# A change to a kernel

A Trainium2 kernel in raw Bass. Each change is traced through the code before it is run; then its result is given, and at the end why.

## The inputs

The reference program's inputs, by name, type and shape:

~~~text
x: float32 [32, 32, 128]
ctx_1024: float32 [32, 257, 128]
L0_xattn_wq: float32 [128, 128]
L0_xattn_bq: float32 [128]
L0_xattn_wk: float32 [128, 128]
L0_xattn_bk: float32 [128]
L0_xattn_wv: float32 [128, 128]
L0_xattn_bv: float32 [128]
L0_xattn_wo: float32 [128, 128]
L0_xattn_bo: float32 [128]
L0_attn_WA: float32 [128, 128]
L0_attn_WB: float32 [128, 128]
L0_attn_WAf: float32 [128, 128]
L0_attn_WBf: float32 [128, 128]
L0_attn_w1: float32 [1, 128]
L0_attn_w2: float32 [1, 128]
L0_attn_b: float32 [1]
L0_attn_Wc: float32 [1, 128]
L0_ffn_gate_kernel: float32 [128, 8]
L0_ffn_w0: float32 [8, 128, 512]
L0_ffn_w1: float32 [8, 128, 512]
L0_ffn_wo: float32 [8, 512, 128]
~~~

## The kernel

This version passes the check below. Parts that the changes do not touch are left out, as marked.

~~~python
from contextlib import ExitStack
import concourse.bass as bass
from concourse import mybir
F32 = mybir.dt.float32
F32R = mybir.dt.float32r
BF16 = mybir.dt.bfloat16
I32 = mybir.dt.int32
U32 = mybir.dt.uint32
ALU = mybir.AluOpType
ACT = mybir.ActivationFunctionType
AX = mybir.AxisListType
B, SQ, D = 32, 32, 128
SKV = 257
KEYS = 256
H, HD = 16, 8
G, J = 4, 4
TOK = B * SQ
NT = TOK // 128
BPT = 128 // SQ
E, F, FC = 8, 512, 4
HALF = TOK // 2
HT = NT // 2
TOPK = 2
SLOT_TILES = (TOPK * TOK + E * 127) // 128
SLOT_BUFS = 6
Y_BUFS = 4
TABLE_ROWS = TOPK * TOK
ROW = D + 2
EPS = 1e-5
Q_SCALE = float(HD) ** -0.5
W_Q, W_K, W_V, W_O, W_B, W_BF = (slice(n * D, (n + 1) * D) for n in range(6))
V_BQ, V_BK, V_BV, V_W1, V_W2, V_B = (slice(n, n + 1) for n in range(6))
KV_BUFS, CTX_BUFS = 4, 3
HEAD_GROUPS = ((0, 1), (1, 4), (4, 8))
LATE_TILES = HEAD_GROUPS[2]
def build(nc, x, ctx_keys, ctx_last, weights, vectors, rows, gate, w01, wo, out):
    with ExitStack() as stack:
        def sb(name, shape, dt=F32):
            return stack.enter_context(nc.sbuf_tensor(name, shape, dt))
        def sem(name):
            return stack.enter_context(nc.semaphore(name))
# ... lines 42 to 94 left out
        before = sb("before", [128, 128], BF16)
# ... lines 96 to 131 left out
        planes = nc.dram_tensor("planes", (TOPK * TOK, D), F32).ap()
        table = nc.dram_tensor("table", (TABLE_ROWS + 1, ROW), F32).ap()
        bank = [stack.enter_context(nc.psum_tensor(f"bank{n}", [128, 512], F32)) for n in range(8)]
# ... lines 135 to 184 left out
        def tile(t):
            return slice(t * 128, (t + 1) * 128)
        def half(n):
            return slice(n * HALF, (n + 1) * HALF)
        def half_tiles(n):
            return slice(n * HT, (n + 1) * HT)
        def half_batches(n):
            return slice(n * B // 2, (n + 1) * B // 2)
        def mixed(n, t):
            return bank[(6, 4)[n] + t // 2][:, (D + 1) * (t % 2):(D + 1) * (t % 2 + 1)]
        def y_stores(s):
            return 16 * (s // Y_BUFS + 1)
        def late_step(b):
            i = LATE_TILES[0] + (b - 1) // 2
            if b < 1 or i >= LATE_TILES[1]:
                return None, None
            return ("turn", "queries")[(b - 1) % 2], i
        def slot_loads(s):
            return 16 * (s // SLOT_BUFS + 1)
# ... lines 204 to 243 left out
        def _(pool):
            steps = [0]
            def own(ins):
                steps[0] += 1
                ins.then_inc(pool_step, 1)
                pool.wait_ge(pool_step, steps[0])
            def inverse_roots(nth):
                pool.wait_ge(var_ready, 2 * nth - 1)
                first = slice(0, HT)
                own(pool.tensor_tensor(rstd[:, first], var_eps[:, first], minus_half[:, first], ALU.pow))
                pool.tensor_tensor(shift[:], minus_mean[:], rstd[:, first], ALU.mult).then_inc(shift_ready, 1)
                pool.wait_ge(var_ready, 2 * nth)
                second = slice(HT, NT)
                pool.tensor_tensor(rstd[:, second], var_eps[:, second], minus_half[:, second], ALU.pow
                                   ).then_inc(rstd_ready, 1)
            def head_inverse_roots(n):
                pool.wait_ge(head_var, n + 1)
                t = slice(*HEAD_GROUPS[n])
                if n == 2:
                    pool.tensor_tensor(rstd[:, t], var_eps[:, t], minus_half[:, t], ALU.pow).then_inc(head_rstd, 1)
                else:
                    own(pool.tensor_tensor(rstd[:, t], var_eps[:, t], minus_half[:, t], ALU.pow))
                    pool.tensor_tensor(shift[:, t], minus_mean[:, t], rstd[:, t], ALU.mult).then_inc(head_shift, 1)
# ... lines 267 to 278 left out
            pool.wait_ge(vec_in, 16)
            pool.tensor_scalar(kv_bias[:, 0, :], kv_bias[:, 0, :], vec_sb[:, V_BK], None, ALU.add).then_inc(kv_bias_ready, 1)
            def expert_constants():
                own(pool.memset(head_rows[:], 1.0))
# ... lines 283 to 309 left out
            def side_constants():
                pool.wait_ge(vec_in, 16)
                for m in range(2):
                    pool.tensor_copy(turn_gate[m][:, 0:D], ident[:])
                    pool.tensor_copy(turn_gate[m][:, D:D + 1], vec_sb[:, (V_W1, V_W2)[m]])
                pool.memset(turn_gate[2][:, D:D + 1], 0.0)
                pool.tensor_scalar(turn_gate[2][:, 0:D], ident[:], -1.0, None, ALU.mult).then_inc(turn_gate_ready, 1)
                pool.wait_ge(row_in, 16)
                for n in range(2):
                    pool.wait_ge(x_in[n], 16)
                pool.tensor_tensor(x1_tok[:], x_tok[:], row_sb[:, 0, :].unsqueeze(1).to_broadcast([128, NT, D]),
                                   ALU.add).then_inc(xbo_ready, 1)
            def last_key(b):
                if b >= KV_BUFS:
                    pool.wait_ge(scores_done, G * (b - KV_BUFS + 1))
                pool.tensor_copy(kv_sb[b % KV_BUFS][:, 0, KEYS:SKV], k_last[:, b:b + 1]).then_inc(k_last_ready, 1)
            def queries(i):
                if i >= 2:
                    pool.wait_ge(scores_done, G * BPT * (i - 1))
                if i < LATE_TILES[0]:
                    pool.wait_ge(head_q_ready, 1)
                else:
                    pool.wait_ge(late_q_ready, i - LATE_TILES[0] + 1)
                shape = [128, BPT, J, SQ]
                pool.tensor_tensor(qbd_sb[i % 2][:],
                                   q_ft[:, tile(i)].rearrange("p (k q) -> p k q", q=SQ).unsqueeze(2).to_broadcast(shape),
                                   head_mask[:].unsqueeze(1).unsqueeze(3).to_broadcast(shape), ALU.mult
                                   ).then_inc(qbd_ready, 1)
            def keep_last(b):
                pool.wait_ge(probs_ready, G * (b + 1))
                pool.tensor_copy(sum_last[:, 1, b, :], p_sb[b % 2][:, :, KEYS]).then_inc(last_kept, 1)
            def add_heads(b):
                pool.wait_ge(o_masked_ready, b + 1)
                m, h = o_masked[b % 2], o_half[b % 2]
                pool.tensor_tensor(h[:], m[:, 0:2, :], m[:, 2:4, :], ALU.add).then_inc(o_half_ready, 1)
                pool.wait_ge(o_half_ready, b + 1)
                pool.tensor_tensor(o_ft[:, SQ * b:SQ * (b + 1)], h[:, 0, :], h[:, 1, :], ALU.add).then_inc(o_added, 1)
            def spread_scales(i):
                pool.wait_ge(scales_ready, i + 1)
                if i >= 1:
                    pool.wait_ge(spread_done, i)
                shape = [128, 2 * BPT * G, SQ]
                pool.tensor_tensor(scale_rows[:].rearrange("p s k g q -> p (s k g) q"),
                                   scales[:].rearrange("p s n -> p (s n)").unsqueeze(2).to_broadcast(shape),
                                   query_ident[:].unsqueeze(1).to_broadcast(shape), ALU.mult).then_inc(scale_rows_ready, 1)
# ... lines 355 to 360 left out
            for b in range(B + 2):
                if b + 2 < B:
                    last_key(b + 2)
                if 1 <= b <= B:
                    keep_last(b - 1)
                if b % BPT == 1 and b + BPT < B:
                    queries(b // BPT + 1)
                if b >= 2:
                    add_heads(b - 2)
                if b % BPT == 1 and b > BPT:
                    spread_scales(b // BPT - 1)
                if b == 4:
# ... lines 373 to 388 left out
            def gather(s):
                pool.indirect_dma_start(slot_sb[s % SLOT_BUFS][:], None, table,
                                        bass.IndirectOffsetOnAxis(slot_row[:, s:s + 1], 0)
                                        ).then_inc(slot_in[s % SLOT_BUFS], 16)
# ... lines 393 to 403 left out
            for s in range(SLOT_TILES):
                pool.wait_ge(y_ready, s + 1)
                pool.indirect_dma_start(
                    planes, bass.IndirectOffsetOnAxis(y_row[s % Y_BUFS][:], 0), y_sb[s % Y_BUFS][:], None,
                    bounds_check=last_row, oob_is_err=False).then_inc(y_stored[s % Y_BUFS], 16)
                if s + SLOT_BUFS < SLOT_TILES:
# ... lines 410 to 414 left out
            def normalise(nth, src, dst):
                act.wait_ge(shift_ready, nth)
                for t in range(HT):
                    last = act.activation(dst[:, t, :], src[:, t, :], ACT.Identity, scale=rstd[:, t:t + 1],
                                          bias=shift[:, t:t + 1])
                last.then_inc(normed[0], 1)
            def features(nth, src_bank):
                act.wait_ge(norm_turned, 2 * nth - 1)
                act.activation(norm_ft[:, half(0)], src_bank[:], ACT.Copy).then_inc(norm_ft_ready[0], 1)
# ... lines 424 to 428 left out
            def head_normalise(n):
                act.wait_ge(head_shift, n + 1)
                for t in range(*HEAD_GROUPS[n]):
                    last = act.activation(norm_tok[:, t, :], x_tok[:, t, :], ACT.Identity, scale=rstd[:, t:t + 1],
                                          bias=shift[:, t:t + 1])
                last.then_inc(head_normed[n], 1)
            def head_features(n, src):
                act.wait_ge(head_turned, n + 1)
                t = slice(128 * HEAD_GROUPS[n][0], 128 * HEAD_GROUPS[n][1])
                act.activation(norm_ft[:, t], src, ACT.Copy).then_inc(head_ft_ready, 1)
# ... lines 439 to 444 left out
            def softmax(b):
                if b >= 2:
                    act.wait_ge(pt_done, 2 * (b - 1))
                    act.wait_ge(last_kept, b - 1)
                for g in range(G):
                    act.wait_ge(max_ready, G * b + g + 1)
                    act.activation(p_sb[b % 2][:, g, :], s_bank[g][:, 0:SKV], ACT.Exp, bias=neg_max[b % 2][:, g:g + 1],
                                   accum_out=sum_last[:, 0, b, g:g + 1]).then_inc(probs_ready, 1)
            def turned(b):
                for t in range(2):
                    act.wait_ge(pt_done, 2 * b + t + 1)
                    if b >= 2:
                        act.wait_ge(pv_done, b - 1)
                    act.activation(pt_sb[b % 2][:, t, :], pt_bank[t][:], ACT.Copy).then_inc((pt0_ready, pt1_ready)[t], 1)
# ... lines 459 to 486 left out
            def slot_features(s):
                act.wait_ge(slot_turned, s + 1)
                if s >= 2:
                    act.wait_ge(up_half_done, s - 1)
                act.activation(slot_ft[s % 2][:], bank[7][:, 0:128], ACT.Copy).then_inc(slot_ft_ready, 1)
            def gate_weights(s):
                expert = act.value_load(tile_expert[0:1, s:s + 1], min_val=0, max_val=E - 1)
                if s >= 2:
                    act.wait_ge(gate_half_done, s - 1)
                act.activation(w01_now[s % 2][:, 0, :], w01_sb[:, bass.ds(expert, 1), 0, :].rearrange("p e f -> p (e f)"),
                               ACT.Copy).then_inc(gate_w_ready, 1)
# ... lines 498 to 511 left out
        def _(pe):
            def keep_clock_up(products, free_bank):
                for _ in range(products):
                    pe.matmul(free_bank[:], ident[:], w_sb[:, 0:512], start=True, stop=True)
            def turn(nth, n, src, dst):
                pe.wait_ge(normed[n], nth)
                for t in range(HT):
                    last = pe.transpose(dst[:, tile(t)], src[:, HT * n + t, :], ident[:])
                last.then_inc(norm_turned, 1)
            def keep_warm(products):
                for _ in range(products):
                    pe.matmul(bank[3][:, 0:128], ident[:], ident[:], start=True, stop=True)
            def head_turn(n, dst):
                pe.wait_ge(head_normed[n], 1)
                first = HEAD_GROUPS[n][0]
                for t in range(*HEAD_GROUPS[n]):
                    last = pe.transpose(dst[:, tile(t - first)], norm_tok[:, t, :], ident[:])
                last.then_inc(head_turned, 1)
            def head_queries(n, dst):
                pe.wait_ge(head_ft_ready, n + 1)
                t = slice(128 * HEAD_GROUPS[n][0], 128 * HEAD_GROUPS[n][1])
                pe.matmul(dst, w_sb[:, W_Q], norm_ft[:, t], start=True, stop=True).then_inc(head_q_done, 1)
            def keys_values(b):
                if b >= 1:
                    pe.wait_ge(kv_ready, b)
                i, k = b // BPT, b % BPT
                if b == 0:
                    pe.wait_ge(ctx_first_in, 16)
                else:
                    pe.wait_ge(ctx_in[i % CTX_BUFS], 16 * (i // CTX_BUFS + 1))
                ctx = ctx_sb[i % CTX_BUFS]
                pe.matmul(kv_bank[:, 0:KEYS], w_sb[:, W_K], ctx[:, k, :], start=True, stop=True)
                for t in range(2):
                    last = pe.matmul(kv_bank[:, KEYS + 128 * t:KEYS + 128 * (t + 1)], ctx[:, k, tile(t)],
                                     w_sb[:, W_V], start=True, stop=True)
                last.then_inc(kv_done, 1)
            def scores(b):
                pe.wait_ge(kv_ready, b + 1)
                pe.wait_ge(k_last_ready, b + 1)
                if b < BPT:
                    pe.wait_ge(first_q_ready, b + 1)
                else:
                    pe.wait_ge(qbd_ready, b // BPT)
                for g in range(G):
# ... lines 556 to 560 left out
            def turn_probs(b):
                pe.wait_ge(probs_ready, G * (b + 1))
                for t in range(2):
                    if b >= 1:
                        pe.wait_ge((pt0_ready, pt1_ready)[t], b)
                    for g in range(G):
                        last = pe.transpose(pt_bank[t][:, tile(g)], p_sb[b % 2][:, g, tile(t)], ident[:])
                    last.then_inc(pt_done, 1)
            def spread(i):
                pe.wait_ge(scale_rows_ready, i + 1)
                for g in range(G):
                    last = pe.matmul(o_bank[SQ * g:SQ * (g + 1), 128:128 + 2 * 128], head_rows[:].rearrange("p j d -> p (j d)"),
                                     scale_rows[:, :, :, g, :], start=True, stop=True)
                last.then_inc(spread_done, 1)
            def weigh_values(b):
                pe.wait_ge(pt0_ready, b + 1)
                pe.wait_ge(pt1_ready, b + 1)
                if b == 0:
                    pe.wait_ge(head_q_ready, 1)
                else:
                    pe.wait_ge(o_masked_ready, b)
                if b > BPT and b % BPT == 1:
                    pe.wait_ge(spread_read, b // BPT)
                step, i = late_step(b)
# ... lines 585 to 595 left out
                last.then_inc(pv_done, 1)
                if b >= BPT and b % BPT == 0:
                    spread(b // BPT - 1)
            pe.wait_ge(consts_ready, 1)
            keep_warm(10)
            head_turn(0, pt_bank[0])
            pe.wait_ge(w_in, 16)
            pe.wait_ge(last_in, 16)
            pe.matmul(s_bank[0][:, 0:B], w_sb[:, W_K], last_sb[:], start=True, stop=True)
            pe.matmul(s_bank[0][:, B:2 * B], w_sb[:, W_V], last_sb[:], start=True, stop=True).then_inc(kl_done, 1)
            keys_values(0)
            head_queries(0, pt_bank[1][:, 0:128])
            keep_warm(2)
            pe.wait_ge(kl_ready, 1)
            scores(0)
            keys_values(1)
            head_turn(1, o_bank)
            for b in range(B):
                if b + 1 < B:
                    scores(b + 1)
                if b + 2 < B:
                    keys_values(b + 2)
                turn_probs(b)
                if b >= 1:
                    weigh_values(b - 1)
                else:
                    head_queries(1, o_bank[:, 0:384])
            weigh_values(B - 1)
            def output_product(n):
                pe.wait_ge(att_ready, HT * (n + 1))
                for t in range(HT):
                    last = pe.matmul(bank[2 + n][:, tile(t)], att_ft[:, tile(HT * n + t)], w_sb[:, W_O],
                                     start=True, stop=True)
                last.then_inc(wo_done, 1)
            output_product(0)
            pe.wait_ge(o_masked_ready, B)
            spread(NT - 1)
            output_product(1)
            keep_clock_up(3, bank[6])
            for n in range(2):
                turn(1, n, norm_tok, bank[4 + n])
            for n in range(2):
                pe.wait_ge(norm_ft_ready[n], 1)
                for m in range(2):
                    pe.matmul(bank[2 * m + n][:], w_sb[:, (W_B, W_BF)[m]], norm_ft[:, half(n)],
                              start=True, stop=True).then_inc(mix_done, 1)
            pe.wait_ge(turn_gate_ready, 1)
            for n in range(2):
                pe.wait_ge(xf_ready, n + 1)
                pe.wait_ge(xb_ready, n + 1)
                pe.wait_ge(edges_ready, n + 1)
                for t in range(HT):
                    b = slice(BPT * (HT * n + t), BPT * (HT * n + t + 1))
                    tokens = (xf_ft[:, b, :].rearrange("p b q -> p (b q)"), xb_ft[:, b, :].rearrange("p b q -> p (b q)"),
                              norm_ft[:, tile(HT * n + t)])
                    for m in range(3):
                        last = pe.matmul(mixed(n, t), tokens[m], turn_gate[m][:], start=(m == 0), stop=(m == 2))
                last.then_inc(mix_turned, 1)
            pe.wait_ge(gate_in, 16)
            keep_clock_up(5, bank[3])
            for n in range(2):
                turn(2, n, rows_tok[:, :, 0, 0:D], bank[n])
            for n in range(2):
                pe.wait_ge(norm_ft_ready[n], 2)
                for t in range(HT):
                    last = pe.matmul(bank[2 + n][:, E * t:E * (t + 1)], norm_ft[:, tile(HT * n + t)], gate_sb[:],
                                     start=True, stop=True)
                last.then_inc(logits_done, 1)
            pe.wait_ge(chosen_ready, 1)
            pe.wait_ge(consts_ready, 10)
            for t in range(NT):
                last = pe.matmul(bank[7][:, 128:128 + E], ones[:], chosen[:, t, :], start=(t == 0),
                                 stop=(t == NT - 1))
            last.then_inc(ranks_done, 1)
            pe.matmul(bank[6][:, 0:NT * E], before[:], chosen[:].rearrange("p t e -> p (t e)"),
                      start=True, stop=False, skip_group_check=True)
            for t in range(1, NT):
                last = pe.matmul(bank[6][:, t * E:NT * E], ones[:],
                                 chosen[:, 0:NT - t, :].rearrange("p t e -> p (t e)"),
                                 start=False, stop=(t == NT - 1), skip_group_check=True)
            last.then_inc(ranks_done, 1)
            pe.wait_ge(row_in_tile_ready, 2)
            for n in range(TOPK * NT):
                if n % NT == 0:
                    pe.wait_ge(at_slot_ready, n // NT + 1)
                for part in range(2):
                    last = pe.matmul(bank[5][:, 0:SLOT_TILES], at_slot[:, n, :], row_in_tile[:, part, n, :],
                                     start=(n == 0 and part == 0), stop=(n == TOPK * NT - 1 and part == 1))
            last.then_inc(slot_row_done, 1)
            def turn_slots(s):
                pe.wait_ge(slot_in[s % SLOT_BUFS], slot_loads(s))
                if s >= 1:
                    pe.wait_ge(slot_ft_ready, s)
                pe.transpose(bank[7][:, 0:128], slot_sb[s % SLOT_BUFS][:, 0:D], ident[:]).then_inc(slot_turned, 1)
            def half_hidden(s, m):
                if m == 0:
                    pe.wait_ge(slot_ft_ready, s + 1)
                pe.wait_ge((gate_w_ready, up_w_ready)[m], s + 1)
                if s >= 2:
                    pe.wait_ge((silu_ready, hid_ready)[m], s - 1)
                for c in range(FC):
                    last = pe.matmul(bank[2 * m + s % 2][:, tile(c)], w01_now[s % 2][:, m, tile(c)], slot_ft[s % 2][:],
                                     start=True, stop=True)
                last.then_inc((gate_half_done, up_half_done)[m], 1)
            def project(s):
                pe.wait_ge(hid_ready, s + 1)
                if s >= 1:
                    pe.wait_ge(y_ready, s)
                for c in range(FC):
                    last = pe.matmul(bank[5][:, 0:D], hid_ft[s % 2][:, c, :],
                                     wo_sb[:, bass.ds(expert[s], 1), c, :].rearrange("p e d -> p (e d)"),
                                     start=(c == 0), stop=(c == FC - 1))
                last.then_inc(y_done, 1)
            pe.wait_ge(tile_expert_ready, 1)
            pe.wait_ge(expert_in, 32 * E)
            expert = {}
            def load_expert(s):
                expert[s] = pe.value_load(tile_expert[0:1, s:s + 1], min_val=0, max_val=E - 1)
            load_expert(0)
            turn_slots(0)
            for s in range(SLOT_TILES):
                half_hidden(s, 0)
                if s + 1 < SLOT_TILES:
                    load_expert(s + 1)
                if s + 1 < SLOT_TILES:
                    turn_slots(s + 1)
                half_hidden(s, 1)
                if s >= 1:
                    project(s - 1)
            project(SLOT_TILES - 1)
        @block.vector
        def _(dve):
            steps = [0]
            def own(ins):
                steps[0] += 1
                ins.then_inc(dve_step, 1)
                dve.wait_ge(dve_step, steps[0])
            def statistics(n, src):
                for t in range(HT * n, HT * (n + 1)):
                    last = dve.bn_stats(stats[:, t, :], src[:, t, :])
                own(last)
                for t in range(HT * n, HT * (n + 1)):
                    last = dve.bn_aggr(mean_var[:, t, :], stats[:, t, :])
                own(last)
                if n == 0:
                    dve.tensor_scalar(minus_mean[:], mean_var[:, 0:HT, 0], -1.0, None, ALU.mult)
                dve.tensor_scalar(var_eps[:, half_tiles(n)], mean_var[:, half_tiles(n), 1], EPS, None, ALU.add
                                  ).then_inc(var_ready, 1)
            def normalise(nth, src, dst):
                dve.wait_ge(rstd_ready, nth)
                for t in range(HT, NT):
                    last = dve.tensor_scalar(dst[:, t, :], src[:, t, :], mean_var[:, t, 0:1],
                                             rstd[:, t:t + 1], ALU.subtract, ALU.mult)
                last.then_inc(normed[1], 1)
            def features(nth, src_bank):
                dve.wait_ge(norm_turned, 2 * nth)
                dve.tensor_copy(norm_ft[:, half(1)], src_bank[:]).then_inc(norm_ft_ready[1], 1)
            def head_statistics(n):
                dve.wait_ge(x_in[min(n, 1)], 16)
                group = range(*HEAD_GROUPS[n])
                for t in group:
                    last = dve.bn_stats(stats[:, t, :], x_tok[:, t, :])
                own(last)
                for t in group:
                    last = dve.bn_aggr(mean_var[:, t, :], stats[:, t, :])
                own(last)
                t = slice(*HEAD_GROUPS[n])
                if n < 2:
                    dve.tensor_scalar(minus_mean[:, t], mean_var[:, t, 0], -1.0, None, ALU.mult)
                dve.tensor_scalar(var_eps[:, t], mean_var[:, t, 1], EPS, None, ALU.add).then_inc(head_var, 1)
            def head_normalise(n):
                dve.wait_ge(head_rstd, 1)
                for t in range(*HEAD_GROUPS[n]):
                    last = dve.tensor_scalar(norm_tok[:, t, :], x_tok[:, t, :], mean_var[:, t, 0:1],
                                             rstd[:, t:t + 1], ALU.subtract, ALU.mult)
                last.then_inc(head_normed[n], 1)
            def first_queries():
                dve.wait_ge(vec_in, 16)
                dve.wait_ge(masks_ready, 3)
                dve.wait_ge(head_q_done, 1)
                shape = [128, J, SQ]
                for k in range(BPT):
                    dve.scalar_tensor_tensor(
                        out=qbd_sb[0][:, k, :, :], in0=pt_bank[1][:, SQ * k:SQ * (k + 1)].unsqueeze(1).to_broadcast(shape),
                        scalar=vec_sb[:, V_BQ], in1=scaled_mask[:].unsqueeze(2).to_broadcast(shape),
                        op0=ALU.add, op1=ALU.mult).then_inc(first_q_ready, 1)
            def head_query_rows():
                dve.wait_ge(head_q_done, 2)
                dve.tensor_scalar(q_ft[:, 128:512], o_bank[:, 0:384], vec_sb[:, V_BQ], Q_SCALE, ALU.add, ALU.mult
                                  ).then_inc(head_q_ready, 1)
            head_statistics(0)
            head_statistics(1)
            dve.wait_ge(blocks_ready, 1)
            dve.tensor_reduce(head_mask[:], head_block[:].rearrange("p (g j) -> p j g", j=J), AX.X, ALU.add
                              ).then_inc(masks_ready, 1)
            dve.wait_ge(consts_ready, 1)
            dve.tensor_reduce(query_ident[:], ident[:].rearrange("p (j q) -> p q j", q=SQ), AX.X, ALU.add
                              ).then_inc(masks_ready, 1)
            dve.wait_ge(masks_ready, 2)
            dve.tensor_scalar(scaled_mask[:], head_mask[:], Q_SCALE, None, ALU.mult).then_inc(masks_ready, 1)
            first_queries()
            head_statistics(2)
            def maxima(b):
                for g in range(G):
                    dve.wait_ge(scores_done, G * b + g + 1)
                    dve.tensor_reduce(neg_max[b % 2][:, g:g + 1], s_bank[g][:, 0:SKV], AX.X, ALU.max,
                                      negate=True).then_inc(max_ready, 1)
            def keys_values(b):
                dve.wait_ge(kv_done, b + 1)
                if b >= KV_BUFS:
                    dve.wait_ge(pv_done, b - KV_BUFS + 1)
                dve.tensor_tensor(kv_sb[b % KV_BUFS][:, :, 0:KEYS], kv_bank[:].rearrange("p (s k) -> p s k", s=2), kv_bias[:],
                                  ALU.add).then_inc(kv_ready, 1)
            def take_output(b):
                dve.wait_ge(pv_done, b + 1)
                if b >= BPT and b % BPT == 0:
                    dve.wait_ge(spread_done, b // BPT)
                if b >= 2:
                    dve.wait_ge(o_added, b - 1)
                step, i = late_step(b)
                if step == "turn":
                    dve.tensor_copy(norm_ft[:, tile(i)], o_bank[:, 384:512]).then_inc(late_ft_ready, 1)
                elif step == "queries":
                    dve.tensor_scalar(q_ft[:, tile(i)], o_bank[:, 384:512], vec_sb[:, V_BQ], Q_SCALE, ALU.add, ALU.mult
                                      ).then_inc(late_q_ready, 1)
                shape = [128, J, SQ]
                dve.tensor_tensor(o_masked[b % 2][:], o_bank[:, 0:128].rearrange("p (j q) -> p j q", q=SQ),
                                  head_mask[:].unsqueeze(2).to_broadcast(shape), ALU.mult).then_inc(o_masked_ready, 1)
            def scale_tile(i):
                dve.wait_ge(last_kept, BPT * (i + 1))
                if i >= 1:
                    dve.wait_ge(scale_rows_ready, i)
                own(dve.reciprocal(scales[:, 0, :], sum_last[:, 0, BPT * i:BPT * (i + 1), :].rearrange("p k g -> p (k g)")))
                dve.tensor_tensor(scales[:, 1, :], scales[:, 0, :],
                                  sum_last[:, 1, BPT * i:BPT * (i + 1), :].rearrange("p k g -> p (k g)"), ALU.mult
                                  ).then_inc(scales_ready, 1)
            def finish_tile(i):
                dve.wait_ge(spread_done, i + 1)
                dve.wait_ge(kl_ready, 1)
                shape = [128, BPT, SQ]
                dve.tensor_tensor(last_part[:].rearrange("p (k q) -> p k q", q=SQ),
                                  o_bank[:, 256:384].rearrange("p (k q) -> p k q", q=SQ),
                                  v_last[:, BPT * i:BPT * (i + 1)].unsqueeze(2).to_broadcast(shape), ALU.mult)
                dve.wait_ge(o_added, BPT * (i + 1))
                dve.tensor_tensor(keys_part[:], o_bank[:, 128:256], o_ft[:, tile(i)], ALU.mult).then_inc(spread_read, 1)
                dve.wait_ge(spread_read, i + 1)
                dve.scalar_tensor_tensor(out=att_ft[:, tile(i)], in0=last_part[:], scalar=vec_sb[:, V_BV],
                                         in1=keys_part[:], op0=ALU.add, op1=ALU.add).then_inc(att_ready, 1)
            dve.wait_ge(kv_bias_ready, 1)
            keys_values(0)
            for b in range(B + 2):
                if b < B:
                    maxima(b)
                if b + 1 < B:
                    keys_values(b + 1)
                if b == 0:
                    head_normalise(2)
                elif b == 1:
                    head_query_rows()
                if b >= BPT and b % BPT == 0:
                    scale_tile(b // BPT - 1)
                if b >= 2:
                    take_output(b - 2)
                    if b - 2 >= BPT and (b - 2) % BPT == 0:
                        finish_tile((b - 2) // BPT - 1)
            finish_tile(NT - 1)
            dve.wait_ge(xbo_ready, 1)
            for n in range(2):
                dve.wait_ge(wo_done, n + 1)
                part = x1_tok[:, half_tiles(n), :].rearrange("p t d -> p (t d)")
                own(dve.tensor_tensor(part, bank[2 + n][:], part, ALU.add))
                statistics(n, x1_tok)
            normalise(1, x1_tok, norm_tok)
            features(1, bank[5])
            for n in range(2):
                dve.wait_ge(mix_done, 2 * n + 2)
                dve.tensor_copy(xb_ft[:, half_batches(n), 0:SQ - 1],
                                bank[2 + n][:].rearrange("p (b q) -> p b q", q=SQ)[:, :, 1:SQ]).then_inc(xb_ready, 1)
            for n in range(2):
                dve.wait_ge(gamma_ready, n + 1)
                dve.wait_ge(u_x1_ready, n + 1)
                for t in range(HT):
                    last = dve.scalar_tensor_tensor(out=x2_tok[:, HT * n + t, :], in0=mixed(n, t)[:, 0:D],
                                                    scalar=gamma[:, HT * n + t:HT * n + t + 1],
                                                    in1=u_x1[:, HT * n + t, :], op0=ALU.mult, op1=ALU.add)
                last.then_inc(x2_ready, 1)
                dve.wait_ge(x2_ready, n + 1)
                statistics(n, x2_tok)
            normalise(2, x2_tok, rows_tok[:, :, 0, 0:D])
            features(2, bank[1])
            for n in range(2):
                dve.wait_ge(logits_done, n + 1)
                logits = bank[2 + n][:, 0:HT * E].rearrange("p (t e) -> p t e", e=E)
                for t in range(HT * n, HT * (n + 1)):
                    last = dve.max(top[:, t, :], logits[:, t % HT, :])
                own(last)
                dve.tensor_tensor(top_d[:, half_tiles(n)], top[:, half_tiles(n), 0], top[:, half_tiles(n), 1],
                                  ALU.subtract).then_inc(top_ready, 1)
                for t in range(HT * n, HT * (n + 1)):
                    last = dve.max_index(top_at[:, t, :], top[:, t, :], logits[:, t % HT, :])
            own(last)
            dve.wait_ge(consts_ready, 10)
            te = [128, NT, E]
            for c in range(TOPK):
                last = dve.tensor_tensor(pick[:, c, :, :], expert_no[:].unsqueeze(1).to_broadcast(te),
                                         top_at[:, :, c:c + 1].to_broadcast(te), ALU.is_equal)
            own(last)
            dve.tensor_tensor(chosen[:], pick[:, 0, :, :], pick[:, 1, :, :], ALU.add).then_inc(chosen_ready, 1)
            ee = [128, E, E]
            dve.wait_ge(ranks_done, 1)
            own(dve.tensor_tensor(square[:], bank[7][:, 128:128 + E].unsqueeze(2).to_broadcast(ee),
                                  tile_starts[:].unsqueeze(1).to_broadcast(ee), ALU.is_gt))
            own(dve.tensor_reduce(n_tiles[:], square[:], AX.X, ALU.add))
            own(dve.tensor_tensor(square[:], n_tiles[:].unsqueeze(1).to_broadcast(ee), expert_before[:], ALU.mult))
            own(dve.tensor_reduce(first_tile[:], square[:], AX.X, ALU.add))
            dve.wait_ge(ranks_done, 2)
            own(dve.scalar_tensor_tensor(out=slot[:], in0=first_tile[:].unsqueeze(1).to_broadcast(te),
                                         scalar=128.0, in1=bank[6][:, 0:NT * E].rearrange("p (t e) -> p t e", e=E),
                                         op0=ALU.mult, op1=ALU.add))
            for c in range(TOPK):
                last = dve.tensor_tensor(pick[:, c, :, :], pick[:, c, :, :], slot[:], ALU.mult)
            own(last)
            own(dve.tensor_reduce(slot_of[:], pick[:], AX.X, ALU.add))
            own(dve.tensor_copy(slot_at[:], slot_of[:]))
            dve.tensor_scalar(slot_tile[:], slot_at[:], 7, None, ALU.logical_shift_right)
            own(dve.tensor_scalar(slot_in_tile[:], slot_at[:], 127, None, ALU.bitwise_and))
            ne = [128, TOPK, NT, SLOT_TILES]
            dve.tensor_tensor(in_tile[:], slot_tile[:].unsqueeze(3).to_broadcast(ne),
                              tile_no[:].unsqueeze(1).unsqueeze(1).to_broadcast(ne), ALU.is_equal).then_inc(in_tile_ready, 1)
            for c in range(TOPK):
                shape = [128, NT, 128]
                dve.tensor_tensor(at_slot[:, NT * c:NT * (c + 1), :], slot_in_tile[:, c, :].unsqueeze(2).to_broadcast(shape),
                                  slot_nos[:].unsqueeze(1).to_broadcast(shape), ALU.is_equal).then_inc(at_slot_ready, 1)
            dve.wait_ge(slot_row_done, 1)
            dve.tensor_scalar(slot_row[:], bank[5][:, 0:SLOT_TILES], -1.0, float(TABLE_ROWS), ALU.mult, ALU.add
                              ).then_inc(slot_row_ready, 1)
            se = [1, SLOT_TILES, E]
            own(dve.tensor_tensor(end_tile[:], first_tile[:], n_tiles[:], ALU.add))
            own(dve.tensor_tensor(tile_after[:], tile_no[0:1, 0:SLOT_TILES].unsqueeze(2).to_broadcast(se),
                                  end_tile[0:1, :].unsqueeze(1).to_broadcast(se), ALU.is_ge))
            own(dve.tensor_reduce(tile_expert_f[:], tile_after[:], AX.X, ALU.add))
            dve.tensor_scalar(tile_expert[:], tile_expert_f[:], float(E - 1), None, ALU.min
                              ).then_inc(tile_expert_ready, 1)
            def keep_meta(s):
                dve.wait_ge(slot_in[s % SLOT_BUFS], slot_loads(s))
                dve.tensor_copy(slot_meta[:, s, :], slot_sb[s % SLOT_BUFS][:, D:ROW]).then_inc(meta_kept, 1)
            def up_weights(s):
                expert = dve.value_load(tile_expert[0:1, s:s + 1], min_val=0, max_val=E - 1)
                if s >= 2:
                    dve.wait_ge(up_half_done, s - 1)
                dve.tensor_copy(w01_now[s % 2][:, 1, :], w01_sb[:, bass.ds(expert, 1), 1, :].rearrange("p e f -> p (e f)")
                                ).then_inc(up_w_ready, 1)
            def weigh_output(s):
                dve.wait_ge(y_done, s + 1)
                dve.wait_ge(meta_kept, s + 1)
                if s >= Y_BUFS:
                    dve.wait_ge(y_stored[s % Y_BUFS], y_stores(s - Y_BUFS))
                dve.tensor_copy(y_row[s % Y_BUFS][:], slot_meta[:, s, 1:2])
                dve.tensor_scalar(y_sb[s % Y_BUFS][:], bank[5][:, 0:D], slot_meta[:, s, 0:1], None,
                                  ALU.mult).then_inc(y_ready, 1)
            dve.wait_ge(expert_in, 32 * E)
            dve.wait_ge(tile_expert_ready, 1)
            up_weights(0)
            keep_meta(0)
            for s in range(SLOT_TILES):
                if s + 1 < SLOT_TILES:
                    keep_meta(s + 1)
                    up_weights(s + 1)
                dve.wait_ge(silu_ready, s + 1)
                dve.wait_ge(up_half_done, s + 1)
                if s >= 2:
                    dve.wait_ge(y_done, s - 1)
                dve.tensor_tensor(hid_ft[s % 2][:].rearrange("p c r -> p (c r)"), silu_sb[s % 2][:], bank[2 + s % 2][:],
                                  ALU.mult).then_inc(hid_ready, 1)
                if s >= 1:
                    weigh_output(s - 1)
            weigh_output(SLOT_TILES - 1)
            for n in range(2):
                t = half_tiles(n)
                dve.wait_ge(plane_in[TOPK * n], 16)
                dve.tensor_tensor(planes_sb[:, 0, t, :], planes_sb[:, 0, t, :], x2_tok[:, t, :], ALU.add
                                  ).then_inc(first_added, 1)
                dve.wait_ge(first_added, n + 1)
                dve.wait_ge(plane_in[TOPK * n + 1], 16)
                dve.tensor_tensor(planes_sb[:, 1, t, :], planes_sb[:, 1, t, :], planes_sb[:, 0, t, :], ALU.add
                                  ).then_inc(sum_ready, 1)
def kernel(**inputs):
    import numpy as np
    import concourse.bacc as bacc
    from concourse.bass_utils import run_bass_kernel_spmd
    a = {name: np.asarray(value) for name, value in inputs.items()}
    ctx = a["ctx_1024"].transpose(2, 0, 1)
    arrays = {
        "x": a["x"].reshape(TOK, D),
        "ctx_keys": ctx[:, :, 0:KEYS],
        "ctx_last": ctx[:, :, KEYS],
        "weights": np.concatenate([a["L0_xattn_wq"].T, a["L0_xattn_wk"].T, a["L0_xattn_wv"].T,
                                   a["L0_xattn_wo"].T, a["L0_attn_WB"].T, a["L0_attn_WBf"].T], axis=1),
        "vectors": np.stack([a["L0_xattn_bq"], a["L0_xattn_bk"], a["L0_xattn_bv"], a["L0_attn_w1"][0], a["L0_attn_w2"][0],
                             np.broadcast_to(a["L0_attn_b"], (D,))], axis=1),
        "rows": a["L0_xattn_bo"].reshape(1, D),
        "gate": a["L0_ffn_gate_kernel"],
        "w01": np.stack([a["L0_ffn_w0"], a["L0_ffn_w1"]], axis=2),
        "wo": a["L0_ffn_wo"].reshape(E, FC, 128, D).transpose(0, 2, 1, 3),
    }
    arrays = {name: np.ascontiguousarray(value) for name, value in arrays.items()}
    nc = bacc.Bacc("TRN2", target_bir_lowering=False, num_devices=1)
    args = [nc.dram_tensor(name, v.shape, mybir.dt.from_np(v.dtype), kind="ExternalInput").ap()
            for name, v in arrays.items()]
    out = nc.dram_tensor("out", (TOK, D), F32, kind="ExternalOutput").ap()
    build(nc, *args, out)
    result = run_bass_kernel_spmd(nc, [arrays], core_ids=[0])
    return result.results[0]["out"].reshape(B, SQ, D)
~~~

## The check

Each version is built for the chip and then run in the instruction-level simulator with its race detector on. The run must end, and the outputs must be finite and agree with the reference within bounds. A version can fail by a data race, a semaphore race, a deadlock, NaN or inf, wrong values, a read of memory that it has not written, or a refusal by the build. The simulator fills memory that was never written with NaN and refuses most reads of bytes that still belong to an earlier tile.

## Change 1, to the kernel above

~~~diff
--- before.py
+++ after.py
@@ -795,11 +795,15 @@
             dve.tensor_scalar(scaled_mask[:], head_mask[:], Q_SCALE, None, ALU.mult).then_inc(masks_ready, 1)
             first_queries()
             head_statistics(2)
-            def maxima(b):
+            def maxima(b, finished=None):
                 for g in range(G):
                     dve.wait_ge(scores_done, G * b + g + 1)
                     dve.tensor_reduce(neg_max[b % 2][:, g:g + 1], s_bank[g][:, 0:SKV], AX.X, ALU.max,
                                       negate=True).then_inc(max_ready, 1)
+                    if finished is not None and g == 0:
+                        scale_last(finished)
+                    if finished is not None and g == 2:
+                        scale_keys(finished)
             def keys_values(b):
                 dve.wait_ge(kv_done, b + 1)
                 if b >= KV_BUFS:
@@ -829,25 +833,30 @@
                 dve.tensor_tensor(scales[:, 1, :], scales[:, 0, :],
                                   sum_last[:, 1, BPT * i:BPT * (i + 1), :].rearrange("p k g -> p (k g)"), ALU.mult
                                   ).then_inc(scales_ready, 1)
-            def finish_tile(i):
+            def scale_last(i):
                 dve.wait_ge(spread_done, i + 1)
                 dve.wait_ge(kl_ready, 1)
                 shape = [128, BPT, SQ]
                 dve.tensor_tensor(last_part[:].rearrange("p (k q) -> p k q", q=SQ),
                                   o_bank[:, 256:384].rearrange("p (k q) -> p k q", q=SQ),
                                   v_last[:, BPT * i:BPT * (i + 1)].unsqueeze(2).to_broadcast(shape), ALU.mult)
+            def scale_keys(i):
                 dve.wait_ge(o_added, BPT * (i + 1))
                 dve.tensor_tensor(keys_part[:], o_bank[:, 128:256], o_ft[:, tile(i)], ALU.mult).then_inc(spread_read, 1)
+            def finish_tile(i):
                 dve.wait_ge(spread_read, i + 1)
                 dve.scalar_tensor_tensor(out=att_ft[:, tile(i)], in0=last_part[:], scalar=vec_sb[:, V_BV],
                                          in1=keys_part[:], op0=ALU.add, op1=ALU.add).then_inc(att_ready, 1)
             dve.wait_ge(kv_bias_ready, 1)
             keys_values(0)
             for b in range(B + 2):
+                finished = b // BPT - 2 if b % BPT == 3 and 2 * BPT <= b < B else None
                 if b < B:
-                    maxima(b)
+                    maxima(b, finished)
                 if b + 1 < B:
                     keys_values(b + 1)
+                if finished is not None:
+                    finish_tile(finished)
                 if b == 0:
                     head_normalise(2)
                 elif b == 1:
@@ -856,8 +865,8 @@
                     scale_tile(b // BPT - 1)
                 if b >= 2:
                     take_output(b - 2)
-                    if b - 2 >= BPT and (b - 2) % BPT == 0:
-                        finish_tile((b - 2) // BPT - 1)
+            scale_last(NT - 1)
+            scale_keys(NT - 1)
             finish_tile(NT - 1)
             dve.wait_ge(xbo_ready, 1)
             for n in range(2):
~~~

### Trace

1. The hunks in order.
 - `maxima(b, finished=None)` may now call `scale_last(finished)` after the reduction for g == 0, and `scale_keys(finished)` after g == 2. It touches `s_bank[g]`, `neg_max`, `max_ready`.
 - `finish_tile` is split in three. `scale_last` waits on `spread_done` and `kl_ready`, reads `o_bank[:, 256:384]` and writes `last_part`. `scale_keys` waits on `o_added`, reads `o_bank[:, 128:256]` and `o_ft`, writes `keys_part` and increments `spread_read`. `finish_tile` waits on `spread_read`, writes `att_ft` and increments `att_ready`.
 - The loop computes `finished`, passes it to `maxima`, and calls `finish_tile(finished)` after `keys_values(b + 1)`.
 - The old call after `take_output(b - 2)` is removed, and `scale_last(NT - 1)`, `scale_keys(NT - 1)` are put before the last `finish_tile`.

2. Constants: B = 32, SQ = 32, so BPT = 128 // 32 = 4, TOK = 1024, NT = 8, HT = 4. Tiles 0 to 7 must each reach `att_ft`.

3. Old schedule. The removed condition `b - 2 >= BPT and (b - 2) % BPT == 0` holds for b = 6, 10, 14, 18, 22, 26, 30, with tile `(b - 2) // BPT - 1` = 0, 1, 2, 3, 4, 5, 6. Tile 7 followed the loop. That makes eight increments of `spread_read` and eight of `att_ready`.

4. New schedule. `b // BPT - 2 if b % BPT == 3 and 2 * BPT <= b < B` holds for b = 11, 15, 19, 23, 27, 31.
 - b = 11 gives 2 - 2 = 0.
 - b = 19 gives 4 - 2 = 2.
 - b = 31 gives 7 - 2 = 5.
 - b = 7 would give -1 and is excluded. b = 32 and 33 are not below B.

 So the loop finishes tiles 0 to 5, and tile 7 follows it. Tile 6 has no trip. Also, tile 0 moves from iteration 6 to iteration 11, five batches later.

5. Question: does anything on another engine need tile 0's reading sooner than Vector iteration 11? The other side of `spread_read` is printed in `weigh_values`: `if b > BPT and b % BPT == 1: pe.wait_ge(spread_read, b // BPT)`. The first such batch is b = 5, which needs 5 // 4 = 1. The only increment is in `scale_keys`, and the first value comes from `scale_keys(0)`. The remainder of `weigh_values` is partly left out, but the wait precedes the omitted lines and the diff alters nothing on the tensor queue.

6. Tensor queue by hand. In its loop, iteration b issues `scores(b + 1)`, `keys_values(b + 2)`, `turn_probs(b)`, `weigh_values(b - 1)`.
 - Iteration 5: scores(6), keys_values(7), turn_probs(5), weigh_values(4), and then `spread(0)` because 4 >= 4 and 4 % 4 == 0.
 - Iteration 6: scores(7), keys_values(8), turn_probs(6), weigh_values(5). The last stops at `spread_read >= 1`.

 Its `last.then_inc(pv_done, 1)` comes after the wait, so `pv_done` stays at 5. `scores(8)`, in iteration 7, is behind the wait on the same queue.

7. Vector queue by hand, to see whether it can supply that 1.
 - Iteration 4: maxima(4), keys_values(5), scale_tile(0), take_output(2).
 - Iteration 6: maxima(6), keys_values(7), take_output(4). This needs `pv_done >= 5` and, since 4 % 4 == 0, `spread_done >= 1`. Both come from tensor iteration 5. `finished` is None, and the old call to finish_tile(0) that stood here is gone.
 - Iteration 7: b % 4 == 3, but 7 < 8, so `finished` is None. maxima(7) can use scores(7), issued before the stall. keys_values(8) needs `kv_done >= 9` and `pv_done >= 5`, both available.
 - take_output(5) then runs `dve.wait_ge(pv_done, 6)`. Its increment is the one behind the tensor queue's stall.

 `scale_keys(0)` stands in maxima(11), four iterations behind this wait.

8. Is there a way out through another engine? `pv_done` is incremented in `weigh_values` alone among the printed lines, and `spread_read` in `scale_keys` alone. Pool iteration 7 stops in `add_heads(5)` at `o_masked_ready >= 6`, which take_output(5) would give, so it only follows. The Scalar engine needs further scores and maxima to go on, and scores(8) is never issued. The two waits close a cycle:
 - Tensor: weigh_values(5) waits for `spread_read` 1.
 - Vector: take_output(5), ahead of scale_keys(0), waits for `pv_done` 6.

 Neither wait depends on timing, so every schedule arrives here. The Trainium skill lists an unsatisfiable set of semaphore waits among the usual causes of kernel-level hangs.

9. A second cycle of the same kind stands behind it. Even without the wait in weigh_values(5), `spread(1)` after weigh_values(8) would be issued in tensor iteration 9 and rewrite `o_bank[:, 128:384]` before iteration 11 of the Vector queue had read tile 0. The waits at b % 4 == 1 hold that off. It cannot be reached here, because the stall is at batch 5.

10. The missing tile 6. `att_ready` would get six increments in the loop and one after it, 7 in all. `output_product(1)` waits for `HT * 2` = 8. The numbering also slips: after six tiles `spread_read` is 6, and tile 7 brings it to 7, while `finish_tile(7)` waits for 8. The Vector queue would stop on its own increment. This is a second certain hang, later than the first.

11. Remaining places, briefly. The new instructions have the same operands as before, so operand legality does not change: `scale_last` and `scale_keys` each take one tensor input from PSUM and one from SBUF. `last_part` to `finish_tile`: the wait on `spread_read` covers `keys_part`, and `last_part` is written before it on the same queue. No buffer, bank or semaphore is new, so no space question arises. None of the moved instructions runs before iteration 11, so no new access can race before the stall; up to there the Vector queue is the old one less finish_tile(0).

12. Weighing. The first fault met is the cycle at batch 5, between `spread_read` and `pv_done`, certain on every schedule. The missing tile 6 would hang later in any case. No race or wrong value can be met earlier, since the changed reads are never issued. The forecast is that the run will not end: the simulator should stop with the tensor queue in weigh_values(5) and the Vector queue in take_output(5).

Verdict before the run: it deadlocks (chance of passing: 2 in 100).

### Result

The version deadlocked.

~~~text
DeadlockException: Deadlock detected!
simulate(): machine quiescent with 21 timeline(s) still parked — deadlock:
  core 0 I-2027: parked on SemWait { wait: SyncWait { sync_type: semaphore, id: 149, ant_name: Some("spread_read"), wait_mode: sem_ge_imm, wait_value: Some(1), wait_reg: None }, receive_overhead_ns: 12 }
  core 0 I-227: parked on SemWait { wait: SyncWait { sync_type: semaphore, id: 142, ant_name: Some("o_masked_ready"), wait_mode: sem_ge_imm, wait_value: Some(6), wait_reg: None }, receive_overhead_ns: 35 }
  core 0 I-4588: parked on SemWait { wait: SyncWait { sync_type: semaphore, id: 141, ant_name: Some("pv_done"), wait_mode: sem_ge_imm, wait_value: Some(6), wait_reg: None }, receive_overhead_ns: 11 }
  core 0 I-77: parked on SemWait { wait: SyncWait { sync_type: semaphore, id: 129, ant_name: Some("kv_done"), wait_mode: sem_ge_imm, wait_value: Some(12), wait_reg: None }, receive_overhead_ns: 0 }
[cut]
~~~

## Trying a fix

Steps 5 to 8 found this: `spread_read` 1 is tensor's wait in `weigh_values(5)`, `pv_done` 6 Vector's in `take_output(5)`, `o_masked_ready` 6 Pool's in `add_heads(5)`. The `finished` line must supply tile 0 by iteration 7, and also tile 6 (step 10). The message is cut.

~~~diff
--- before.py
+++ after.py
@@ -851,5 +851,5 @@
             keys_values(0)
             for b in range(B + 2):
-                finished = b // BPT - 2 if b % BPT == 3 and 2 * BPT <= b < B else None
+                finished = b // BPT - 1 if b % BPT == 3 and BPT <= b < B else None
                 if b < B:
                     maxima(b, finished)
~~~

Iterations 7, 11 to 31 now finish tiles 0 to 6, and tile 7 follows, so both counts reach 8. In `maxima(7)`, `scores(7)`, `spread(0)` and `add_heads(3)` precede the stalled waits, so `scale_keys(0)` can run before `take_output(5)`. The same holds every four batches. The tensor queue is held at `spread_read` while `o_bank` is read. The risk is a left-out wait around `scores`; it looks small. Chance of passing: 94 in 100.

The patched version passed the check.

The pass agrees with the new trips and counts, which were worked out from the code; the patched version was not run on a chip. The patch cures the fault: it corrects the tile number and the first trip, and adds no wait. It gives up no part of the split, since the reads of tiles 0 to 6 stay between the reductions of `maxima`. The forecast's guess that left-out waits around `scores` pose little risk was not contradicted.

## Why change 1 failed

The deciding rule comes from the code: on an in-order queue, the instruction that releases another engine must stand ahead of every wait that only that engine can satisfy afterwards. Before the change, `finish_tile(0)` ran in Vector iteration 6, after `take_output(4)` and ahead of `take_output(5)`. A chip would hang too, because the cycle depends on no timing; not run there.

The trace in hindsight. The forecast was right, and steps 5 to 8 decided it.

Step 9 does not show its "A second cycle of the same kind": without the wait, `spread(1)` would rewrite `o_bank[:, 128:384]` before tile 0 was read. That is an overwrite, with no mutual wait.

Step 10's count holds for `spread_read`: six trips plus tile 7 give at most 7 increments against the 8 that `finish_tile(7)` needs. Its "7 in all" for `att_ready` is false: `finish_tile(7)` would stop at that wait, before its own increment, and leave `att_ready` at 6. The step also missed an earlier stop that the missing tile causes. `weigh_values(29)` needs `spread_read` 7 where the loop gives 6, and `take_output(29)`, ahead of tile 7 on the Vector queue, waits for the `pv_done` 30 behind it. The failing run stopped before it could show this. The patched version has none of these faults, since b = 31 gives tile 6, and each tile is read before the next spread is allowed.

Step 8's remark on the Scalar engine rests on its left-out order of calls. The omitted part of `weigh_values` did not matter.

To carry over. When a consumer step moves to a later iteration of a software-pipelined loop, find the other engine's wait on its semaphore and check that the step still precedes, on its own queue, every wait which that engine releases only after its own. Also list the indices produced by the new condition and confirm that each tile occurs once.
